# A change to a kernel

A Trainium2 kernel in raw Bass. Each change is traced through the code before it is run; then its result is given, and at the end why.

## The inputs

The reference program's inputs, by name, type and shape:

~~~text
L0_attn_x: float32 [8, 256, 256]
L0_attn_w_qkv: float32 [768, 256]
L0_attn_w_lr: float32 [6, 256]
L0_attn_w_o: float32 [256, 256]
L0_attn_w0: float32 [2, 128, 128]
L0_attn_w1: float32 [2, 128, 128]
L0_attn_w2: float32 [2, 128, 128]
L0_attn_o_norm_w: float32 [128]
L0_ffn_gate_w: float32 [16, 256]
L0_ffn_w13: float32 [16, 352, 256]
L0_ffn_w2: float32 [16, 256, 176]
L0_ffn_sw13: float32 [704, 256]
L0_ffn_sw2: float32 [256, 352]
L0_c: float32 [8, 256]
L0_wmod: float32 [256, 1536]
~~~

## The kernel

This version passes the check below. Parts that the changes do not touch are left out, as marked.

~~~python
import math
import struct
from contextlib import ExitStack
import concourse.bass as bass
from concourse import mybir
F32 = mybir.dt.float32
F32R = mybir.dt.float32r
BF16 = mybir.dt.bfloat16
ALU = mybir.AluOpType
ACT = mybir.ActivationFunctionType
AX = mybir.AxisListType
P = 128
B, L, D = 8, 256, 256
T = B * L
NT = T // P
TPB = L // P
BLK = 512
NBLK = T // BLK
KC = D // P
NH, HD = 2, 128
QKV = 3 * D
NLR = 3 * NH
NMAT = B * NH * 3
MPG = BLK // P
NGRP = NMAT // MPG
E, I, TOPK = 16, 176, 6
IS = 2 * I
ROWS = E * I + IS
CH = -(-ROWS // P)
CPG = 5
NWG = CH // CPG
EARLY = 2
COMBINE_AT = (3, 8)
LAG = 3
SHARED = -(-IS // P)
assert SHARED * P + E * I == CH * P
WCOLS = KC * 2 * P + D
LN_EPS = 1e-5
L2_EPS = 1e-5
BASE_LR = 0.01
BASE_LR_INV = BASE_LR + math.log(-math.expm1(-BASE_LR))
NS_COEFFS = [(4.0848, -6.8946, 2.927), (3.9505, -6.3029, 2.6377), (3.7418, -5.5913, 2.3037),
             (2.8769, -3.1427, 1.2046), (2.8366, -3.0525, 1.2012)]
NS_STEPS = len(NS_COEFFS)
SA, CA, GA, SB_, CB, GB = range(6)
LG0 = BLK // 4
def as_bf16(v):
    bits = struct.unpack("<I", struct.pack("<f", v))[0]
    bits = (bits + 0x7FFF + ((bits >> 16) & 1)) & 0xFFFF0000
    return struct.unpack("<f", struct.pack("<I", bits))[0]
NS = [tuple(as_bf16(v) for v in abc) for abc in NS_COEFFS]
def build(nc, x_d, c_d, wmod_d, qkvw_d, w02_d, w1_d, wnat_d, wo_d, onw_d, gate_d, ident_d, moew_d, comb_d, out_d):
    ctx = ExitStack()
    with ctx:
        def sem(name):
            return ctx.enter_context(nc.semaphore(name))
        top = [(nc.sbuf_base + 63) // 64 * 64]
        def region(nbytes):
            at = top[0]
            top[0] = at + (nbytes + 63) // 64 * 64
            assert top[0] <= nc.sbuf_usable_end, top[0] - nc.sbuf_usable_end
            return at
        def at(name, shape, dt, offset):
            return nc.alloc_sbuf_tensor_at(name, shape, dt, offset=offset)
        def sb(name, shape, dt):
            n = 1
            for s in shape[1:]:
                n *= s
            return at(name, shape, dt, region(n * (2 if dt == BF16 else 4)))
# ... lines 70 to 89 left out
        X = at("X", [P, NMAT, P], BF16, R_q)
        WT = at("WT", [P, NMAT, P], F32, R_kT)
# ... lines 92 to 99 left out
        def carve(start, names):
            made, where = [], start
            for name, shape, dt in names:
                n = 2 if dt == BF16 else 4
                for s in shape[1:]:
                    n *= s
                made.append(at(name, shape, dt, where))
                where += (n + 31) // 32 * 32
            return made, where
# ... lines 109 to 123 left out
        (XT, Ar, Br), end = carve(R_tmp, [
            ("XT", [P, NMAT, P], BF16), ("Ar", [P, 2, BLK], BF16), ("Br", [P, 2, BLK], BF16)])
# ... lines 126 to 143 left out
        aI = sb("aI", [P, NS_STEPS, P], BF16)
# ... lines 145 to 192 left out
        banks = [ctx.enter_context(nc.psum_tensor(f"ps{i}", [P, 2 * BLK], F32)) for i in range(4)]
        def bank(i):
            return banks[i // 2][:, (i % 2) * BLK:(i % 2 + 1) * BLK]
        S = {n: sem(n) for n in (
            "ld_xa", "ld_xb", "ld_xc", "ld_mod", "ld_mod2", "ld_id", "ld_qkv", "ld_c", "ld_wn", "ld_w", "ld_raw0", "ld_raw1", "st_out",
            "const", "silu_c", "mod_ps", "mod_sb", "mod_ok", "ga_ps", "ga_sb", "ga_ok", "wo_ok", "st_ga", "ld_ga", "wog_ok", "wn_ss", "wn_ok",
            "stat1", "agg1", "var1", "rs_ok", "xn_ok", "tr_ps", "h1_ok", "h1_hi", "h1_lo", "qw_hi", "qw_lo",
            "qkv_ps", "qk_sb", "v_sb", "sq_ok", "ss_ok", "nrm_k", "nrm_q", "nrm_e", "nrm_ok", "sc_k", "sc_q", "at_ps", "at_sb_a", "at_sb_v",
            "lr_z", "lr_e", "lr_c", "lr_ok",
            "up_ps", "sig", "b_sg", "b_u", "b_ds", "b_dhb", "b_hid", "b_t", "b_dg", "b_kl", "b_vl", "dw_ps", "dw_sb",
            "xb_ok", "f_ss", "g_sq", "f_s7",
            "f_ps", "f_sum", "f_norm", "f_b", "f_inv", "x_init", "t0_ps", "t0_a", "t0_v", "t_ps", "t_sb", "a_ps", "a_sb", "b_ps", "b_sb", "x_ps", "x_sb",
            "w_ok", "wt_ps", "wt_sb", "wsq_ok", "rss_ok", "rsq_ok", "ws_pow", "ws_chain", "ws_pool", "w_scale", "w_scale_p",
            "gh_ps", "g_ok", "gh_ok", "o_ps", "o_ok", "osq_ok", "oss_ps", "oss_v", "rr_ok", "y_ps", "x1a", "x1_ok",
            "x1t_ps", "x1t_ok", "stat2", "agg2", "var2", "rs2_ok", "xn2_ok", "tr2_ps", "h2_ok", "hi_ok", "lo_ok",
            "lg_ps", "rt", "rt_sub", "rt_ex", "cmb_ok", "cmb_ps", "combT_ok", "st_comb", "ld_cw0", "ld_cw1", "ld_cw2",
            "w_hi", "w_prep", "e_up", "e_sg", "e_a", "e_p", "e_hi", "e_lo", "e_dn", "y_acc")}
        WIDE = 4
        def scaled(b):
            return (S["w_scale"], b + 1) if b < 2 else (S["w_scale_p"], b - 1)
        block = ctx.enter_context(nc.Block())
        def bc(ap, n):
            return ap.to_broadcast(list(ap.shape[:-1]) + [n])
        def gate_ps(i):
            return up_bank(i)[:, :, 0, :]
        def hid_ps(i):
            return up_bank(i)[:, :, 1, :]
        def up_bank(i):
            return banks[i][:, :].rearrange("p (m g d) -> p m g d", m=4, g=2)
        def dh_ps(i):
            return bank(4 + i).rearrange("p (m d) -> p m d", d=P)
        def xt_ps(m):
            return bank(6 + m % 2).bitcast(BF16)[:, 0:BLK].rearrange("p (a d) -> p a d", d=P)
        FIRST_T = [4, 5, 2, 3, 4, 5, 6, 7, 6, 7, 6, 7]
        TURN_AT = {0: 6, 1: 7, 2: 8, 5: 9, 8: 10, 9: 11}
        def first_xt_ps(g):
            return bank(FIRST_T[g]).bitcast(BF16)[:, 0:BLK].rearrange("p (a d) -> p a d", d=P)
        def frob_ps(b):
            return bank(1)[:, 0:6] if b == B - 2 else bank(7)[:, 3 * P:3 * P + 6]
        NU = NWG * NBLK * CPG
        def unit(n):
            wg, blk, c = n // (NBLK * CPG), n // CPG % NBLK, n % CPG
            return wg, blk, c, slice(blk * BLK, (blk + 1) * BLK)
        def is_shared(n):
            return unit(n)[0] * CPG + unit(n)[2] < SHARED
# ... lines 238 to 245 left out
        def gate_bank(n):
            return bank((2, 4, 0)[n % 3])
        def lin_bank(n):
            return bank((3, 5, 1)[n % 3])
        def comb_ps(half, i):
            n = COMBINE_AT[half] + 1
            return (gate_bank(n), lin_bank(n))[i][0:E, :]
        @block.sync
        def _(sp):
            sp.dma_start(cT[:, :, :], c_d).then_inc(S["ld_c"], 16)
            sp.dma_start(x[:, 0:4, :], x_d[:, 0:4, :]).then_inc(S["ld_xa"], 16)
            sp.dma_start(x[:, 4:8, :], x_d[:, 4:8, :]).then_inc(S["ld_xb"], 16)
            sp.dma_start(x[:, 8:, :], x_d[:, 8:, :]).then_inc(S["ld_xc"], 16)
            sp.dma_start(w02[:, :, :], w02_d).then_inc(S["ld_w"], 16)
            sp.dma_start(w1s[:, :, :], w1_d).then_inc(S["ld_w"], 16)
            sp.dma_start(gatew[:, :, :], gate_d).then_inc(S["ld_w"], 16)
            gate_rows = comb_d[0]
            sp.wait_ge(S["ga_ok"], 4)
            sp.dma_start(gate_rows.rearrange("(b d) -> b d", d=D), garow[:, :]).then_inc(S["st_ga"], 16)
            sp.wait_ge(S["st_ga"], 16)
            for h in range(NH):
                sp.dma_start(wog[:, :, h, :], gate_rows.partition_broadcast(P).rearrange("p (b d) -> p b d", d=D)).then_inc(S["ld_ga"], 16)
            sp.wait_ge(S["dw_ps"], B)
            def weights(j):
                if j >= 2:
                    sp.wait_ge(S["w_prep"], j - 1)
                sp.dma_start(raw[:, j % 2, :], moew_d[:, j, :]).then_inc(S[f"ld_raw{j % 2}"], 16)
            for j in range(CPG):
                weights(j)
            for n in range(NU):
                wg, blk, c, tok = unit(n)
                for half in range(2):
                    if n == half * (NBLK // 2) * CPG:
                        sp.wait_ge(S["ld_ga"], 16 * NH)
                        sp.wait_ge(S["combT_ok"], 2 * (half + 1))
                        cols = slice(half * T // 2, (half + 1) * T // 2)
                        sp.dma_start(comb_d[:, cols], combT[:, cols]).then_inc(S["st_comb"], 16)
                        sp.wait_ge(S["st_comb"], 16 * (half + 1))
                if n in turn:
                    k = turn[n]
                    if k >= 3:
                        sp.wait_ge(S["e_p"], routed[k - 3] + 1)
                    else:
                        sp.wait_ge(S["y_ps"], NT)
                    for e, p0, p1 in pieces[k]:
                        sp.dma_start(cw[p0:p1, k % 3, :], comb_d[e, tok].partition_broadcast(p1 - p0)).then_inc(S[f"ld_cw{k % 3}"], 16)
                step = n % (NBLK * CPG) - 4
                if step >= 0 and step % 2 == 0 and step // 2 < CPG and wg + 1 < NWG:
                    weights((wg + 1) * CPG + step // 2)
            for i in range(NBLK):
                for c in range(KC):
                    sp.wait_ge(S["y_acc"], 2 * KC * ((NWG - 1) * NBLK + i) + 2 * (c + 1))
                    sp.dma_start(out_d[:, c, i * BLK:(i + 1) * BLK], x1T[:, c, i * BLK:(i + 1) * BLK]).then_inc(S["st_out"], 16)
            sp.wait_ge(S["st_out"], 16 * NBLK * KC)
        @block.gpsimd
        def _(po):
# ... lines 302 to 305 left out
            def inverse_deviation(blk):
                po.wait_ge(S["var1"], blk + 1)
                po.tensor_tensor(rstd[:, blk * 4:blk * 4 + 4], var2[:, blk * 4:blk * 4 + 4], mhalf[:, :], ALU.pow).then_inc(S["rs_ok"], 1)
            def h1_low(b):
                po.wait_ge(S["h1_hi"], b + 1)
                if b >= 2:
                    po.wait_ge(S["qkv_ps"], TPB * (b - 1))
                po.tensor_tensor(h1lo[:, b % 2, :, :], h1T[:, b % 2, :, :], h1hi[:, b % 2, :, :].bitcast(F32), ALU.subtract).then_inc(S["h1_lo"], 1)
# ... lines 314 to 335 left out
            def frobenius(b):
                m = slice(6 * b, 6 * b + 6)
                po.wait_ge(S["f_sum"], b + 1)
                po.tensor_tensor(fnb[:, m], fsum[:, m], half[:, 0:6], ALU.pow).then_inc(S["f_norm"], 1)
                po.wait_ge(S["f_norm"], b + 1)
                po.tensor_scalar(fnb[:, m], fnb[:, m], 1e-7, None, ALU.add).then_inc(S["f_b"], 1)
            def key_rates(b):
                i, t = b % 2, b * TPB
                if b >= 2:
                    po.wait_ge(S["dw_ps"], b - 1)
                for h in range(NH):
                    for dst, j in ((kl0, 0), (kl2, 2)):
                        out = dst[i][:, :, :].rearrange("p (t h) d -> p t h d", h=NH)[:, :, h, :]
                        po.tensor_tensor(out, qk[:, NH + h, t:t + TPB, :], bc(lr[:, t:t + TPB, 3 * h + j:3 * h + j + 1], P),
                                         ALU.mult).then_inc(S["b_kl"], 1)
            def gate_slope(b):
                po.wait_ge(S["b_u"], b + 1)
                po.tensor_tensor(u[:, :, :], s_sb[b % 2][:, :, :], u[:, :, :], ALU.subtract).then_inc(S["b_ds"], 1)
# ... lines 354 to 364 left out
            def split_weights(j):
                wg, c = divmod(j, CPG)
                if c == 0:
                    if wg == 0:
                        po.wait_ge(S["x_init"], B)
                        po.wait_ge(S["dw_ps"], B)
                    elif wg == 1:
                        po.wait_ge(S["y_ps"], NT)
                        po.wait_ge(S["tr2_ps"], B)
                    else:
                        po.wait_ge(S["e_dn"], (wg - 1) * NBLK * CPG)
                po.wait_ge(S[f"ld_raw{j % 2}"], 16 * (j // 2 + 1))
                po.tensor_copy(whi[wg % 2][:, c, :], raw[:, j % 2, :]).then_inc(S["w_hi"], 1)
                po.wait_ge(S["w_hi"], j + 1)
                po.tensor_tensor(wlo[wg % 2][:, c, :], raw[:, j % 2, :], whi[wg % 2][:, c, :].bitcast(F32),
                                 ALU.subtract).then_inc(S["w_prep"], 1)
            for j in range(CPG):
                split_weights(j)
            po.wait_ge(S["wo_ok"], 1)
            po.wait_ge(S["ld_ga"], 16 * NH)
            for b in range(B):
                po.tensor_tensor(wog[:, b, :, :], wog[:, b, :, :], woT[:, :, :], ALU.mult).then_inc(S["wog_ok"], 1)
            def row_roots(b):
                m = slice(6 * b, 6 * b + 6)
                po.wait_ge(S["rss_ok"], b + 1)
                po.tensor_tensor(rowsn[:, m], rows[:, m], half[:, 0:6], ALU.pow).then_inc(S["ws_pow"], 1)
            for g in range(NGRP):
                if g == NGRP - 2:
                    row_roots(0)
                po.wait_ge(S["x_sb"], NGRP * (NS_STEPS - 1) + g + 1)
                wv = dw[:, g * MPG:(g + 1) * MPG, :]
                po.tensor_tensor(wv, wv, X[:, g * MPG:(g + 1) * MPG, :], ALU.add).then_inc(S["w_ok"], 1)
            def row_scales(b):
                m = slice(6 * b, 6 * b + 6)
                if b < WIDE:
                    po.wait_ge(S["rss_ok"], b + 1)
                else:
                    po.wait_ge(S["rsq_ok"], 6 * (b - WIDE + 1))
                po.tensor_tensor(rowsn[:, m], rows[:, m], half[:, 0:6], ALU.pow).then_inc(S["ws_pool"], 1)
                po.wait_ge(S["ws_pool"], 3 * b - 5)
                po.tensor_scalar(rowsi[:, m], rowsn[:, m], L2_EPS, None, ALU.add).then_inc(S["ws_pool"], 1)
                po.wait_ge(S["ws_pool"], 3 * b - 4)
                po.tensor_tensor(rowsn[:, m], rowsi[:, m], mone[:, :], ALU.pow).then_inc(S["ws_pool"], 1)
                po.wait_ge(S["ws_pool"], 3 * b - 3)
                po.tensor_tensor(wsc[:, b, :], rowsn[:, m], wnorm[:, :], ALU.mult).then_inc(S["w_scale_p"], 1)
# ... lines 410 to 422 left out
        def _(ac):
# ... lines 424 to 430 left out
            def h1_out(b):
                ac.wait_ge(S["tr_ps"], b + 1)
                if b >= 2:
                    ac.wait_ge(S["h1_lo"], b - 1)
                for c in range(KC):
                    ac.activation(h1T[:, b % 2, c, :], bank(b % 2)[:, c * L:(c + 1) * L], ACT.Identity,
                                  scale=modc[:, CA, c, b:b + 1], bias=modc[:, SA, c, b:b + 1]).then_inc(S["h1_ok"], 1)
                ac.wait_ge(S["h1_ok"], KC * (b + 1))
                if b >= 2:
                    ac.wait_ge(S["qkv_ps"], TPB * (b - 1))
                ac.activation(h1hi[:, b % 2, :, :], h1T[:, b % 2, :, :], ACT.Copy).then_inc(S["h1_hi"], 1)
            def turned_out(blk, kind):
                for h in range(NH):
                    n = blk * 6 + kind * NH + h
                    ac.wait_ge(S["at_ps"], n + 1)
                    dst = (vT, kT)[kind]
                    ac.activation(dst[:, h, blk * BLK:(blk + 1) * BLK], bank(2 + n % 2), ACT.Copy).then_inc(S["at_sb_a"], 1)
            def sigmoid(b):
                i = b % 2
                ac.wait_ge(S["up_ps"], b + 1)
                if b >= 2:
                    ac.wait_ge(S["b_ds"], b - 1)
                ac.activation(s_sb[i][:, :, :], gate_ps(i), ACT.Sigmoid, bias=zero[:, :]).then_inc(S["sig"], 1)
# ... lines 454 to 457 left out
            for t in range(NT + 5):
# ... lines 459 to 482 left out
                if t == NT:
                    sigmoid(0)
                    ac.wait_ge(S["lr_z"], 2)
                    ac.activation(lra[:, :, :], lra[:, :, :], ACT.Exp, scale=-1.0, bias=zero[:, :]).then_inc(S["lr_e"], 1)
            ac.wait_ge(S["lr_ok"], 1)
            def sum_out(b):
                ac.wait_ge(S["f_ps"], b + 1)
                ac.activation(fsum[:, 6 * b:6 * b + 6], frob_ps(b), ACT.Copy).then_inc(S["f_sum"], 1)
            def first_turned(g):
                ac.wait_ge(S["t0_ps"], g + 1)
                ac.activation(XT[:, g * MPG:(g + 1) * MPG, :], first_xt_ps(g), ACT.Copy).then_inc(S["t0_a"], 1)
            def grads_out(b):
                for h in range(NH):
                    m = b * 6 + h * 3
                    if h == 0:
                        ac.wait_ge(S["dw_ps"], b + 1)
                    ac.activation(dw[:, m:m + 3, :], bank(6 + h)[:, 0:3 * P].rearrange("p (a d) -> p a d", d=P),
                                  ACT.Copy).then_inc(S["dw_sb"], 1)
            def grad_squares(b):
                ac.wait_ge(S["xb_ok"], b + 1)
                for m in range(b * 6, b * 6 + 6):
                    if m:
                        ac.wait_ge(S["f_ss"], m)
                    ac.activation(junk[:, :], X[:, m, :], ACT.Square, bias=zero[:, :], accum_out=fss[:, m:m + 1]).then_inc(S["f_ss"], 1)
            for b in range(B):
# ... lines 508 to 512 left out
                for tl in range(TPB):
                    for h in range(NH):
                        ac.activation(vl1[i][:, tl * NH + h, :], v[:, h, t + tl, :], ACT.Copy,
                                      scale=lr[:, t + tl, 3 * h + 1:3 * h + 2]).then_inc(S["b_vl"], 1)
                if b >= 2:
                    grad_squares(b - 2)
# ... lines 519 to 530 left out
            def row_squares(b):
                ac.wait_ge(S["w_ok"], (6 * b + 5) // MPG + 1)
                if b >= 2:
                    ac.wait_ge(S["rss_ok"], b - 1)
                ac.activation(wsq[b % 2][:, :, :], dw[:, 6 * b:6 * b + 6, :], ACT.Square, bias=zero[:, :]).then_inc(S["wsq_ok"], 1)
            for r in range(NGRP * NS_STEPS + 2):
                n = r
                if n < NGRP * NS_STEPS:
                    ac.wait_ge(S["a_ps"], n + 1)
                    if n >= 2:
                        ac.wait_ge(S["b_sb"], n - 1)
                    ac.activation(Ar[:, n % 2, :], bank(n % 2), ACT.Copy, scale=NS[n // NGRP][1]).then_inc(S["a_sb"], 1)
                if TURN_AT.get(r - 1, 1) % 2 == 0:
                    first_turned(TURN_AT[r - 1])
                if r == 3:
                    sum_out(B - 1)
                n = r - 2
                if n >= 0:
                    g = n % NGRP
                    ac.wait_ge(S["x_ps"], n + 1)
                    ac.activation(X[:, g * MPG:(g + 1) * MPG, :], bank(4 + n % 2).rearrange("p (a d) -> p a d", d=P),
                                  ACT.Copy).then_inc(S["x_sb"], 1)
                if r == NGRP * NS_STEPS - 2:
                    row_squares(0)
            row_squares(1)
            def exponentials(half):
                tiles = slice(half * (NT // 2), (half + 1) * (NT // 2))
                ac.wait_ge(S["rt_sub"], half + 1)
                ac.activation(ex[:, tiles, :], ex[:, tiles, :], ACT.Exp, bias=zero[:, :]).then_inc(S["rt_ex"], 1)
            def combine_out(half):
                ac.wait_ge(S["cmb_ps"], half + 1)
                for i in range(2):
                    blk = 2 * half + i
                    ac.activation(combT[:, blk * BLK:(blk + 1) * BLK], comb_ps(half, i), ACT.Copy).then_inc(S["combT_ok"], 1)
            def gate_out(b):
                ac.wait_ge(S["gh_ps"], b + 1)
                ac.wait_ge(*scaled(b))
                if b >= 2:
                    ac.wait_ge(S["gh_ok"], NH * (b - 1))
                for h in range(NH):
                    ac.activation(g_sb[:, b % 2, h, :], bank(2)[:, h * L:(h + 1) * L], ACT.Silu,
                                  scale=wsc[:, b, 3 * h:3 * h + 1], bias=zero[:, :]).then_inc(S["g_ok"], 1)
            def summed_squares(b):
                ac.wait_ge(S["w_ok"], (6 * b + 5) // MPG + 1)
                for m in range(6 * b, 6 * b + 6):
                    if m > 6 * WIDE:
                        ac.wait_ge(S["rsq_ok"], m - 6 * WIDE)
                    ac.activation(junk[:, :], dw[:, m, :], ACT.Square, bias=zero[:, :], accum_out=rows[:, m:m + 1]).then_inc(S["rsq_ok"], 1)
# ... lines 579 to 581 left out
            for s in range(B + 1):
                if s >= 1:
                    ac.wait_ge(S["x1t_ps"], s)
                    ac.activation(x1T[:, :, (s - 1) * L:s * L], bank(6).rearrange("p (c t) -> p c t", c=KC), ACT.Copy).then_inc(S["x1t_ok"], 1)
                if s < B:
                    b = s
# ... lines 588 to 596 left out
                if b >= 0:
# ... lines 598 to 600 left out
                    for c in range(KC):
                        ac.activation(h2T[:, c, tok], bank(1)[:, c * L:(c + 1) * L], ACT.Identity,
                                      scale=modc[:, CB, c, b:b + 1], bias=modc[:, SB_, c, b:b + 1]).then_inc(S["h2_ok"], 1)
                    ac.wait_ge(S["h2_ok"], KC * (b + 1))
                    ac.wait_ge(S["rsq_ok"], 6 * (min(B, b + 6) - WIDE))
                    ac.activation(h2hi[:, :, tok], h2T[:, :, tok], ACT.Copy).then_inc(S["hi_ok"], 1)
                for b in {0: (4, 5), 1: (6,), 2: (7,)}.get(s, ()):
                    summed_squares(b)
            def high(n):
                ac.wait_ge(S["e_p"], n + 1)
                if n >= 4:
                    ac.wait_ge(S["e_dn"], n - 3)
                ac.activation(ahi[:, n % 4, :], pm[:, n % 3, :], ACT.Copy).then_inc(S["e_hi"], 1)
# ... lines 614 to 626 left out
        def _(pe_):
            mm = pe_.matmul
            def modulation(js):
                for j in js:
                    for c in range(KC):
                        for kc in range(KC):
                            last = mm(bank(3)[:, (j * KC + c) * B:(j * KC + c + 1) * B],
                                      wmod[:, kc, j * D + c * P:j * D + (c + 1) * P], scT[:, kc, :], start=(kc == 0), stop=(kc == KC - 1))
                last.then_inc(S["mod_ps"], 1)
            def xn_turned(b):
                pe_.wait_ge(S["xn_ok"], TPB * (b + 1))
                if b >= 2:
                    pe_.wait_ge(S["h1_ok"], KC * (b - 1))
                for c in range(KC):
                    for tl in range(TPB):
                        last = pe_.transpose(bank(b % 2)[:, c * L + tl * P:c * L + (tl + 1) * P], xn[:, (b * TPB + tl) % 4, c * P:(c + 1) * P], ident[:, :])
                last.then_inc(S["tr_ps"], 1)
# ... lines 644 to 729 left out
            def frob_sums(b):
                if b < B - 1:
                    pe_.wait_ge(S["f_ss"], 6 * (b + 1))
                else:
                    pe_.wait_ge(S["f_s7"], 1)
                mm(frob_ps(b), ones[:, :], fss[:, 6 * b:6 * b + 6], start=True, stop=True).then_inc(S["f_ps"], 1)
            def first_turn(g):
                pe_.wait_ge(S["x_init"], (4 * g + 3) // 6 + 1)
                for before in range(g):
                    if FIRST_T[before] == FIRST_T[g]:
                        pe_.wait_ge(S["t0_v" if before % 2 else "t0_a"], before // 2 + 1)
                if g == 6:
                    pe_.wait_ge(S["dw_sb"], NH * B)
                elif g >= 9:
                    pe_.wait_ge(S["t_sb"], {9: 2, 10: 5, 11: 6}[g])
                for a in range(MPG):
                    last = pe_.transpose(first_xt_ps(g)[:, a, :], X[:, g * MPG + a, :], identb[:, :])
                last.then_inc(S["t0_ps"], 1)
            pe_.wait_ge(S["const"], 7 + NS_STEPS)
            for b in range(1, B + 1):
                if b < B:
                    fast_up(b)
                if b >= 3:
                    pe_.wait_ge(S["dw_sb"], NH * (b - 1))
                    if b >= 4:
                        pe_.wait_ge(S["f_sum"], b - 3)
                    frob_sums(b - 3)
                if b == B:
                    pe_.wait_ge(S["b_dg"], B)
                    for g in range(3):
                        first_turn(g)
                    pe_.wait_ge(S["f_sum"], B - 2)
                grads(b - 1)
            frob_sums(B - 2)
            for g in range(3, 6):
                first_turn(g)
            NR = NGRP * NS_STEPS
            def weights_turned(g):
                pe_.wait_ge(S["w_ok"], g + 1)
                if g >= 2:
                    pe_.wait_ge(S["wt_sb"], g - 1)
                else:
                    pe_.wait_ge(S["t_sb"], NR - NGRP)
                for a in range(MPG):
                    last = pe_.transpose(bank(6 + g % 2)[:, a * P:(a + 1) * P], dw[:, g * MPG + a, :], ident[:, :])
                last.then_inc(S["wt_ps"], 1)
            for r in range(NR + 4):
                n = r
                if n < NR:
                    g = n % NGRP
                    if n >= NGRP:
                        pe_.wait_ge(S["t_sb"], n + 1 - NGRP)
                    else:
                        pe_.wait_ge(S["t0_v" if n % 2 else "t0_a"], n // 2 + 1)
                    if n >= 2:
                        pe_.wait_ge(S["a_sb"], n - 1)
                    elif n == 1:
                        pe_.wait_ge(S["f_sum"], B - 1)
                    for a in range(MPG):
                        XTm = XT[:, g * MPG + a, :]
                        last = mm(bank(n % 2)[:, a * P:(a + 1) * P], XTm, XTm, start=True, stop=True)
                    last.then_inc(S["a_ps"], 1)
                n = r - 1
                if 0 <= n < NR:
                    pe_.wait_ge(S["a_sb"], n + 1)
                    if n >= 2:
                        pe_.wait_ge(S["b_sb"], n - 1)
                    else:
                        pe_.wait_ge(S["t0_v" if n else "t0_a"], 2)
                    for a in range(MPG):
                        Am = Ar[:, n % 2, a * P:(a + 1) * P]
                        last = mm(bank(2 + n % 2)[:, a * P:(a + 1) * P], Am, Am, start=True, stop=True)
                    last.then_inc(S["b_ps"], 1)
                n = r - 2
                if 0 <= n < NR:
                    g = n % NGRP
                    pe_.wait_ge(S["b_sb"], n + 1)
                    if n >= 2:
                        pe_.wait_ge(S["x_sb"], n - 1)
                    else:
                        pe_.wait_ge(S["t0_v" if n else "t0_a"], 3)
                    for a in range(MPG):
                        o = bank(4 + n % 2)[:, a * P:(a + 1) * P]
                        Xm = X[:, g * MPG + a, :]
                        mm(o, aI[:, n // NGRP, :], Xm, start=True, stop=False)
                        last = mm(o, Br[:, n % 2, a * P:(a + 1) * P], Xm, start=False, stop=True)
                    last.then_inc(S["x_ps"], 1)
                n = r - 3
                if 0 <= n < NR - NGRP:
                    g, m = n % NGRP, NGRP + n
                    pe_.wait_ge(S["x_sb"], n + 1)
                    if n >= 2:
                        pe_.wait_ge(S["t_sb"], n - 1)
                    if n in (0, 6):
                        pe_.wait_ge(S["t0_a"], 5 if n == 0 else 6)
                    elif n in (1, 3, 7):
                        if n == 1:
                            pe_.wait_ge(S["f_sum"], B)
                        pe_.wait_ge(S["t0_v"], {1: 4, 3: 5, 7: 6}[n])
                    for a in range(MPG):
                        last = pe_.transpose(xt_ps(m)[:, a, :], X[:, g * MPG + a, :], identb[:, :])
                    last.then_inc(S["t_ps"], 1)
                if r in TURN_AT:
                    first_turn(TURN_AT[r])
                if r == 2:
                    pe_.wait_ge(S["t0_v"], 4)
                    frob_sums(B - 1)
                n = r - 4
                if NR - NGRP <= n < NR - 2:
                    weights_turned(n % NGRP)
            def gate_hidden(b):
                if b >= 1:
                    pe_.wait_ge(S["gh_ok"], NH * b)
                else:
                    pe_.wait_ge(S["b_sb"], NR)
                pe_.wait_ge(S["wt_sb"], (6 * b + 5) // MPG + 1)
                for h in range(NH):
                    for o, j in ((bank(2), 0), (bank(3), 2)):
                        last = mm(o[:, h * L:(h + 1) * L], WT[:, b * 6 + 3 * h + j, :], qT[:, h, b * L:(b + 1) * L], start=True, stop=True)
                last.then_inc(S["gh_ps"], 1)
            def outputs(b):
                pe_.wait_ge(S["gh_ok"], NH * (b + 1))
                if b >= 1:
                    pe_.wait_ge(S["o_ok"], NH * b)
                for h in range(NH):
                    last = mm(bank(4)[:, h * L:(h + 1) * L], WT[:, b * 6 + 3 * h + 1, :], gh[:, b % 2, h, :], start=True, stop=True)
                last.then_inc(S["o_ps"], 1)
# ... lines 857 to 865 left out
                    for kc in range(KC):
                        cols = slice(kc * 2 * P + part * P, kc * 2 * P + (part + 1) * P)
                        hi, lo = whi[wg % 2][:, c, cols], wlo[wg % 2][:, c, cols]
                        for k, (w_, a_) in enumerate(((hi, h2hi), (lo, h2hi), (hi, h2lo))):
                            last = mm(o, w_, a_[:, kc, tok], start=(kc == 0 and k == 0), stop=(kc == KC - 1 and k == 2))
                last.then_inc(S["e_up"], 1)
            gate_hidden(0)
            for g in range(NGRP - 2, NGRP):
                weights_turned(g)
            pe_.wait_ge(S["x_sb"], NR)
            outputs(0)
            for s in range(B + 2):
                if s >= B - 1 and s - (B - 1) < EARLY:
                    up(s - (B - 1))
                if s + 1 < B:
                    gate_hidden(s + 1)
                b = s
                if b < B:
                    pe_.wait_ge(S["osq_ok"], b + 1)
# ... lines 885 to 944 left out
            def combine_turned(half):
                pe_.wait_ge(S["cmb_ok"], half + 1)
                n = COMBINE_AT[half] + 1
                if n >= 3:
                    pe_.wait_ge(S["e_p"], n - 2)
                for i in range(2):
                    for a in range(4):
                        last = pe_.transpose(comb_ps(half, i)[:, a * P:(a + 1) * P], cmb[:, half * (NT // 2) + 4 * i + a, :], ident[:, :])
                last.then_inc(S["cmb_ps"], 1)
# ... lines 954 to 964 left out
        def _(ve):
# ... lines 966 to 971 left out
            def stats(blk):
                for t in range(blk * 4, blk * 4 + 4):
                    ve.bn_stats(st[:, t, :], x[:, t, :]).then_inc(S["stat1"], 1)
                for t in range(blk * 4, blk * 4 + 4):
                    ve.wait_ge(S["stat1"], t + 1)
                    ve.bn_aggr(mv[:, t, :], st[:, t, :]).then_inc(S["agg1"], 1)
                ve.wait_ge(S["agg1"], 4 * (blk + 1))
                ve.tensor_scalar(var2[:, blk * 4:blk * 4 + 4], mv[:, blk * 4:blk * 4 + 4, 1], LN_EPS, None, ALU.add).then_inc(S["var1"], 1)
            def normalise(b):
                ve.wait_ge(S["rs_ok"], b * TPB // 4 + 1)
                if b >= 2:
                    ve.wait_ge(S["tr_ps"], b - 1)
                for t in range(b * TPB, (b + 1) * TPB):
                    ve.tensor_scalar(xn[:, t % 4, :], x[:, t, :], mv[:, t, 0:1], rstd[:, t:t + 1], ALU.subtract, ALU.mult).then_inc(S["xn_ok"], 1)
            def gate_of(dst, src, mag, sign, done, base):
                ve.scalar_tensor_tensor(out=mag, in0=src, scalar=-1.0, in1=src, op0=ALU.mult, op1=ALU.max).then_inc(done, 1)
                ve.tensor_scalar(sign, src, 0.0, 2.0, ALU.is_ge, ALU.mult).then_inc(done, 1)
                ve.wait_ge(done, base + 2)
                ve.tensor_scalar(mag, mag, 0.25, None, ALU.max).then_inc(done, 1)
                ve.wait_ge(done, base + 3)
                ve.scalar_tensor_tensor(out=dst, in0=sign, scalar=-1.0, in1=mag, op0=ALU.add, op1=ALU.mult).then_inc(done, 1)
            def q_out(blk):
                for h in range(NH):
                    n = blk * 6 + 2 * NH + h
                    ve.wait_ge(S["at_ps"], n + 1)
                    ve.tensor_copy(qT[:, h, blk * BLK:(blk + 1) * BLK], bank(2 + n % 2)).then_inc(S["at_sb_v"], 1)
# ... lines 998 to 1060 left out
            def through_gate(b):
                i = b % 2
                ve.wait_ge(S["sig"], b + 1)
                if b >= 2:
                    ve.wait_ge(S["dw_ps"], b - 1)
                if b >= 1:
                    ve.wait_ge(S["b_dg"], b)
                ve.tensor_tensor(sg[:, :, :], s_sb[i][:, :, :], gate_ps(i), ALU.mult).then_inc(S["b_sg"], 1)
                ve.wait_ge(S["b_sg"], b + 1)
                ve.scalar_tensor_tensor(out=u[:, :, :], in0=s_sb[i][:, :, :], scalar=-1.0, in1=sg[:, :, :], op0=ALU.add, op1=ALU.mult).then_inc(S["b_u"], 1)
                ve.tensor_tensor(hid[i][:, :, :], sg[:, :, :], hid_ps(i), ALU.mult).then_inc(S["b_hid"], 1)
                ve.tensor_tensor(dhb[i][:, :, :], sg[:, :, :], dh_ps(i), ALU.mult).then_inc(S["b_dhb"], 1)
# ... lines 1073 to 1082 left out
            def step(ins):
                nonlocal n_c
                n_c += 1
                ins.then_inc(S["lr_c"], 1)
                ve.wait_ge(S["lr_c"], n_c)
# ... lines 1088 to 1097 left out
            def cast_grads(b):
                ve.wait_ge(S["dw_sb"], NH * (b + 1))
                ve.tensor_copy(X[:, b * 6:b * 6 + 6, :], dw[:, b * 6:b * 6 + 6, :]).then_inc(S["xb_ok"], 1)
            def x_init(b):
                m = slice(6 * b, 6 * b + 6)
                ve.wait_ge(S["f_b"], b + 1)
                ve.reciprocal(finv[:, m], fnb[:, m]).then_inc(S["f_inv"], 1)
                ve.wait_ge(S["f_inv"], b + 1)
                ve.tensor_tensor(X[:, m, :], X[:, m, :], bc(finv[:, m].rearrange("p (a o) -> p a o", o=1), P), ALU.mult).then_inc(S["x_init"], 1)
            def first_turned(g):
                ve.wait_ge(S["t0_ps"], g + 1)
                ve.tensor_copy(XT[:, g * MPG:(g + 1) * MPG, :], first_xt_ps(g)).then_inc(S["t0_v"], 1)
            for b in range(B):
                i = b % 2
# ... lines 1112 to 1129 left out
            ve.wait_ge(S["g_sq"], 1)
            ve.tensor_reduce(fss[:, 6 * (B - 1):], gsq[:, :, :], AX.X, ALU.add).then_inc(S["f_s7"], 1)
            first_turned(5)
            NR = NGRP * NS_STEPS
            n_w = 0
            def wstep(ins):
                nonlocal n_w
                n_w += 1
                ins.then_inc(S["ws_chain"], 1)
                ve.wait_ge(S["ws_chain"], n_w)
            def row_sums(b):
                ve.wait_ge(S["wsq_ok"], b + 1)
                ve.tensor_reduce(rows[:, 6 * b:6 * b + 6], wsq[b % 2][:, :, :], AX.X, ALU.add).then_inc(S["rss_ok"], 1)
            def row_scales(b):
                m = slice(6 * b, 6 * b + 6)
                ve.wait_ge(S["ws_pow"], b + 1)
                wstep(ve.tensor_scalar(rowsi[:, m], rowsn[:, m], L2_EPS, None, ALU.add))
                wstep(ve.reciprocal(rowsn[:, m], rowsi[:, m]))
                ve.wait_ge(S["wn_ok"], 1)
                ve.tensor_tensor(wsc[:, b, :], rowsn[:, m], wnorm[:, :], ALU.mult).then_inc(S["w_scale"], 1)
            for r in range(NR + 5):
                if r in (3, 6):
                    x_init(B - 2 if r == 3 else B - 1)
                if TURN_AT.get(r - 1, 0) % 2:
                    first_turned(TURN_AT[r - 1])
                n = r - 1
                if 0 <= n < NR:
                    ve.wait_ge(S["b_ps"], n + 1)
                    if n >= 2:
                        ve.wait_ge(S["x_ps"], n - 1)
                    _, b_, c_ = NS[n // NGRP]
                    ve.scalar_tensor_tensor(out=Br[:, n % 2, :], in0=bank(2 + n % 2), scalar=c_ / (b_ * b_), in1=Ar[:, n % 2, :],
                                            op0=ALU.mult, op1=ALU.add).then_inc(S["b_sb"], 1)
                n = r - 3
                if 0 <= n < NR - NGRP:
                    g, m = n % NGRP, NGRP + n
                    ve.wait_ge(S["t_ps"], n + 1)
                    ve.tensor_copy(XT[:, g * MPG:(g + 1) * MPG, :], xt_ps(m)).then_inc(S["t_sb"], 1)
                n = r - 5
                if n >= NR - NGRP:
                    g = n % NGRP
                    ve.wait_ge(S["wt_ps"], g + 1)
                    ve.tensor_copy(WT[:, g * MPG:(g + 1) * MPG, :], bank(6 + g % 2).rearrange("p (a d) -> p a d", d=P)).then_inc(S["wt_sb"], 1)
                if r == NR:
                    row_sums(0)
                if r == NR + 2:
                    row_scales(0)
            n_r = 0
            def rstep(ins):
                nonlocal n_r
                n_r += 1
                ins.then_inc(S["rt"], 1)
                ve.wait_ge(S["rt"], n_r)
            def col(ap, tiles):
                return bc(ap[:, tiles].rearrange("p (t o) -> p t o", o=1), E)
            def route_scores(half):
                tiles = slice(half * (NT // 2), (half + 1) * (NT // 2))
                lg = bank(7)[:, LG0:LG0 + NT * E].rearrange("p (t e) -> p t e", e=E)[:, tiles, :]
                ve.wait_ge(S["lg_ps"], (half + 1) * (B // 2))
                rstep(ve.tensor_reduce(mx[:, tiles], lg, AX.X, ALU.max))
                ve.tensor_tensor(ex[:, tiles, :], lg, col(mx, tiles), ALU.subtract).then_inc(S["rt_sub"], 1)
            def route_probs(half):
                tiles = slice(half * (NT // 2), (half + 1) * (NT // 2))
                ve.wait_ge(S["rt_ex"], half + 1)
                rstep(ve.tensor_reduce(sm[:, tiles], ex[:, tiles, :], AX.X, ALU.add))
                rstep(ve.reciprocal(sm[:, tiles], sm[:, tiles]))
                ve.memset(pe[:, tiles, E:E + 2], -1.0)
                rstep(ve.tensor_tensor(pe[:, tiles, 0:E], ex[:, tiles, :], col(sm, tiles), ALU.mult))
            def route_top(half):
                tiles = slice(half * (NT // 2), (half + 1) * (NT // 2))
                for t in range(tiles.start, tiles.stop):
                    ins = ve.max(top8[:, t, :], pe[:, t, 0:E])
                rstep(ins)
                rstep(ve.memset(top8[:, tiles, TOPK:8], -1.0))
                for t in range(tiles.start, tiles.stop):
                    ins = ve.match_replace(rep[:, t, :], top8[:, t, :], pe[:, t, :], -1.0)
                rstep(ins)
                rstep(ve.tensor_scalar(msk[:, tiles, :], rep[:, tiles, 0:E], -1.0, None, ALU.is_equal))
            def route_combine(half):
                tiles = slice(half * (NT // 2), (half + 1) * (NT // 2))
                rstep(ve.tensor_tensor(cmb[:, tiles, :], pe[:, tiles, 0:E], msk[:, tiles, :], ALU.mult))
                rstep(ve.tensor_reduce(sm[:, tiles], cmb[:, tiles, :], AX.X, ALU.add))
                rstep(ve.tensor_scalar(sm[:, tiles], sm[:, tiles], 1e-20, None, ALU.add))
                rstep(ve.reciprocal(mx[:, tiles], sm[:, tiles]))
                ve.tensor_tensor(cmb[:, tiles, :], cmb[:, tiles, :], col(mx, tiles), ALU.mult).then_inc(S["cmb_ok"], 1)
            def low_part(b):
                tok = slice(b * L, (b + 1) * L)
                ve.wait_ge(S["hi_ok"], b + 1)
                ve.tensor_tensor(h2lo[:, :, tok], h2T[:, :, tok], h2hi[:, :, tok].bitcast(F32), ALU.subtract).then_inc(S["lo_ok"], 1)
            def gate_hidden(b):
                ve.wait_ge(*scaled(b))
                if b >= 2:
                    ve.wait_ge(S["o_ps"], b - 1)
                for h in range(NH):
                    ve.wait_ge(S["g_ok"], NH * b + h + 1)
                    ve.scalar_tensor_tensor(out=gh[:, b % 2, h, :], in0=bank(3)[:, h * L:(h + 1) * L], scalar=wsc[:, b, 3 * h + 2:3 * h + 3],
                                            in1=g_sb[:, b % 2, h, :], op0=ALU.mult, op1=ALU.mult).then_inc(S["gh_ok"], 1)
# ... lines 1227 to 1276 left out
            def low(n):
                ve.wait_ge(S["e_hi"], n + 1)
                if n >= 3:
                    ve.wait_ge(S["e_dn"], n - 2)
                ve.tensor_tensor(alo[:, n % 3, :], pm[:, n % 3, :], ahi[:, n % 4, :].bitcast(F32), ALU.subtract).then_inc(S["e_lo"], 1)
            def add_y(q):
                blk = q % NBLK
                ve.wait_ge(S["e_dn"], (q + 1) * CPG)
                for c in range(KC):
                    for i in range(BLK // L):
                        b = blk * (BLK // L) + i
                        y = x1T[:, c, b * L:(b + 1) * L]
                        ve.scalar_tensor_tensor(out=y, in0=bank(6 + c)[:, i * L:(i + 1) * L], scalar=modc[:, GB, c, b:b + 1], in1=y,
                                                op0=ALU.mult, op1=ALU.add).then_inc(S["y_acc"], 1)
# ... lines 1291 to 1324 left out
def kernel(**inputs):
# ... lines 1326 to 1329 left out
    def parts(m, n):
        return np.ascontiguousarray(m.reshape(n, m.shape[0] // n, *m.shape[1:]).swapaxes(0, 1))
# ... lines 1332 to 1357 left out
    args = [nc.dram_tensor(f"in_{k}", v.shape, mybir.dt.from_np(v.dtype), kind="ExternalInput").ap() for k, v in arrays.items()]
    out = nc.dram_tensor("out_0", (P, KC, T), F32, kind="ExternalOutput").ap()
    comb = nc.dram_tensor("combine", (E, T), F32).ap()
# ... lines 1361 to 1365 left out
~~~

## The check

Each version is built for the chip and then run in the instruction-level simulator with its race detector on. The run must end, and the outputs must be finite and agree with the reference within bounds. A version can fail by a data race, a semaphore race, a deadlock, NaN or inf, wrong values, a read of memory that it has not written, or a refusal by the build. The simulator fills memory that was never written with NaN and refuses most reads of bytes that still belong to an earlier tile. The race detector takes semaphore waits and drains, with what follows from them, as order. Queue order serves between TensorE's matmuls and transposes, except in the row-tile case below; on another engine it does not order a compute instruction's write after an earlier compute instruction's read, whatever the distance. It also counts as data races, when nothing orders them, two engines on one PSUM bank and 32-partition quadrant, reads included; two matmuls from different row tiles of one tiling mode into one bank and quadrant; and two Pool instructions in which different Q7 cores both read or both write the same 16 partitions, the cores being counted from each operand's start partition. A wait on an engine's compute instruction covers its earlier compute instructions. Most reads of SBUF or PSUM bytes last written under another tensor's name are refused, padding included.

## Change 1, to the kernel above

~~~diff
--- before.py
+++ after.py
@@ -201,7 +201,7 @@
             "lr_z", "lr_e", "lr_c", "lr_ok",
             "up_ps", "sig", "b_sg", "b_u", "b_ds", "b_dhb", "b_hid", "b_t", "b_dg", "b_kl", "b_vl", "dw_ps", "dw_sb",
             "xb_ok", "f_ss", "g_sq", "f_s7",
-            "f_ps", "f_sum", "f_norm", "f_b", "f_inv", "x_init", "t0_ps", "t0_a", "t0_v", "t_ps", "t_sb", "a_ps", "a_sb", "b_ps", "b_sb", "x_ps", "x_sb",
+            "f_ps", "f_sum", "f_norm", "f_b", "f_inv", "x_init", "t0_ps", "t0_a", "t0_v", "t_ps", "t_sb", "xt_ld0", "xt_ld1", "xt_ld2", "xt_ld3", "a_ps", "a_sb", "b_ps", "b_sb", "x_ps", "x_sb", "x_sv",
             "w_ok", "wt_ps", "wt_sb", "wsq_ok", "rss_ok", "rsq_ok", "ws_pow", "ws_chain", "ws_pool", "w_scale", "w_scale_p",
             "gh_ps", "g_ok", "gh_ok", "o_ps", "o_ok", "osq_ok", "oss_ps", "oss_v", "rr_ok", "y_ps", "x1a", "x1_ok",
             "x1t_ps", "x1t_ok", "stat2", "agg2", "var2", "rs2_ok", "xn2_ok", "tr2_ps", "h2_ok", "hi_ok", "lo_ok",
@@ -225,6 +225,15 @@
             return bank(6 + m % 2).bitcast(BF16)[:, 0:BLK].rearrange("p (a d) -> p a d", d=P)
         FIRST_T = [4, 5, 2, 3, 4, 5, 6, 7, 6, 7, 6, 7]
         TURN_AT = {0: 6, 1: 7, 2: 8, 5: 9, 8: 10, 9: 11}
+        BY_DMA = range(13, NGRP * (NS_STEPS - 1), 2)
+        ON_PE = [n for n in range(NGRP * (NS_STEPS - 1)) if n not in BY_DMA]
+        ON_VECTOR = range(16, NGRP * (NS_STEPS - 1), 6)
+        def turned_by(n):
+            k = (n - BY_DMA.start) // 2
+            return (S[f"xt_ld{k % 4}"], 16 * (k // 4 + 1)) if n in BY_DMA else (S["t_sb"], ON_PE.index(n) + 1)
+        def made(n):
+            vector = len([k for k in ON_VECTOR if k <= n])
+            return (S["x_sv"], vector) if n in ON_VECTOR else (S["x_sb"], n + 1 - vector)
         def first_xt_ps(g):
             return bank(FIRST_T[g]).bitcast(BF16)[:, 0:BLK].rearrange("p (a d) -> p a d", d=P)
         def frob_ps(b):
@@ -272,6 +281,12 @@
                 sp.dma_start(raw[:, j % 2, :], moew_d[:, j, :]).then_inc(S[f"ld_raw{j % 2}"], 16)
             for j in range(CPG):
                 weights(j)
+            for n in BY_DMA:
+                g = n % NGRP
+                if n >= BY_DMA.start + 8:
+                    sp.wait_ge(*turned_by(n - 8))
+                sp.wait_ge(*made(n))
+                sp.dma_start_transpose(XT[:, g * MPG:(g + 1) * MPG, :], X[:, g * MPG:(g + 1) * MPG, :]).then_inc(turned_by(n)[0], 16)
             for n in range(NU):
                 wg, blk, c, tok = unit(n)
                 for half in range(2):
@@ -391,7 +406,7 @@
             for g in range(NGRP):
                 if g == NGRP - 2:
                     row_roots(0)
-                po.wait_ge(S["x_sb"], NGRP * (NS_STEPS - 1) + g + 1)
+                po.wait_ge(*made(NGRP * (NS_STEPS - 1) + g))
                 wv = dw[:, g * MPG:(g + 1) * MPG, :]
                 po.tensor_tensor(wv, wv, X[:, g * MPG:(g + 1) * MPG, :], ALU.add).then_inc(S["w_ok"], 1)
             def row_scales(b):
@@ -545,7 +560,7 @@
                 if r == 3:
                     sum_out(B - 1)
                 n = r - 2
-                if n >= 0:
+                if n >= 0 and n not in ON_VECTOR:
                     g = n % NGRP
                     ac.wait_ge(S["x_ps"], n + 1)
                     ac.activation(X[:, g * MPG:(g + 1) * MPG, :], bank(4 + n % 2).rearrange("p (a d) -> p a d", d=P),
@@ -769,7 +784,7 @@
                 if g >= 2:
                     pe_.wait_ge(S["wt_sb"], g - 1)
                 else:
-                    pe_.wait_ge(S["t_sb"], NR - NGRP)
+                    pe_.wait_ge(S["t_sb"], len(ON_PE))
                 for a in range(MPG):
                     last = pe_.transpose(bank(6 + g % 2)[:, a * P:(a + 1) * P], dw[:, g * MPG + a, :], ident[:, :])
                 last.then_inc(S["wt_ps"], 1)
@@ -778,7 +793,7 @@
                 if n < NR:
                     g = n % NGRP
                     if n >= NGRP:
-                        pe_.wait_ge(S["t_sb"], n + 1 - NGRP)
+                        pe_.wait_ge(*turned_by(n - NGRP))
                     else:
                         pe_.wait_ge(S["t0_v" if n % 2 else "t0_a"], n // 2 + 1)
                     if n >= 2:
@@ -805,7 +820,7 @@
                     g = n % NGRP
                     pe_.wait_ge(S["b_sb"], n + 1)
                     if n >= 2:
-                        pe_.wait_ge(S["x_sb"], n - 1)
+                        pe_.wait_ge(*made(n - 2))
                     else:
                         pe_.wait_ge(S["t0_v" if n else "t0_a"], 3)
                     for a in range(MPG):
@@ -815,11 +830,11 @@
                         last = mm(o, Br[:, n % 2, a * P:(a + 1) * P], Xm, start=False, stop=True)
                     last.then_inc(S["x_ps"], 1)
                 n = r - 3
-                if 0 <= n < NR - NGRP:
-                    g, m = n % NGRP, NGRP + n
-                    pe_.wait_ge(S["x_sb"], n + 1)
-                    if n >= 2:
-                        pe_.wait_ge(S["t_sb"], n - 1)
+                if n in ON_PE:
+                    g, m = n % NGRP, ON_PE.index(n)
+                    pe_.wait_ge(*made(n))
+                    if m >= 2:
+                        pe_.wait_ge(S["t_sb"], m - 1)
                     if n in (0, 6):
                         pe_.wait_ge(S["t0_a"], 5 if n == 0 else 6)
                     elif n in (1, 3, 7):
@@ -872,7 +887,7 @@
             gate_hidden(0)
             for g in range(NGRP - 2, NGRP):
                 weights_turned(g)
-            pe_.wait_ge(S["x_sb"], NR)
+            pe_.wait_ge(*made(NR - 1))
             outputs(0)
             for s in range(B + 2):
                 if s >= B - 1 and s - (B - 1) < EARLY:
@@ -1160,10 +1175,15 @@
                     _, b_, c_ = NS[n // NGRP]
                     ve.scalar_tensor_tensor(out=Br[:, n % 2, :], in0=bank(2 + n % 2), scalar=c_ / (b_ * b_), in1=Ar[:, n % 2, :],
                                             op0=ALU.mult, op1=ALU.add).then_inc(S["b_sb"], 1)
+                n = r - 2
+                if n in ON_VECTOR:
+                    g = n % NGRP
+                    ve.wait_ge(S["x_ps"], n + 1)
+                    ve.tensor_copy(X[:, g * MPG:(g + 1) * MPG, :], bank(4 + n % 2).rearrange("p (a d) -> p a d", d=P)).then_inc(S["x_sv"], 1)
                 n = r - 3
-                if 0 <= n < NR - NGRP:
-                    g, m = n % NGRP, NGRP + n
-                    ve.wait_ge(S["t_ps"], n + 1)
+                if n in ON_PE:
+                    g, m = n % NGRP, ON_PE.index(n)
+                    ve.wait_ge(S["t_ps"], m + 1)
                     ve.tensor_copy(XT[:, g * MPG:(g + 1) * MPG, :], xt_ps(m)).then_inc(S["t_sb"], 1)
                 n = r - 5
                 if n >= NR - NGRP:
~~~

### Trace

1. Hunks in order.
 - Semaphores: `xt_ld0`..`xt_ld3` and `x_sv` are new.
 - Helpers: `BY_DMA`, `ON_PE`, `ON_VECTOR`, `turned_by`, `made`.
 - SP: a loop of `dma_start_transpose` from X to XT (SBUF, bf16, `[128,4,128]`), placed between the first five `weights(j)` and the main loop.
 - Pool: the `w_ok` wait goes through `made`.
 - ACT: skips the X copies of `ON_VECTOR`.
 - PE: `weights_turned` waits `len(ON_PE)`; the A product waits `turned_by(n - NGRP)`; the X product waits `made(n - 2)`; transposes run only for `ON_PE`, with banks 6 and 7 indexed by m; `outputs(0)` waits `made(NR - 1)`.
 - DVE: new X copies from bank 4, and XT copies only for `ON_PE`.

2. Numbers. NMAT = 48, MPG = 4, NGRP = 12, NR = 60. `BY_DMA` = 13, 15, ..., 47, which is 18 values. `ON_PE` = 0..12 and 14, 16, ..., 46, which is 13 + 17 = 30. `ON_VECTOR` = 16, 22, 28, 34, 40, 46, all even, so all lie in `ON_PE`. DMA turns only odd groups; the vector copies only write even groups (4 and 10).

3. Do the counts of `made` match the increments? ACT copies 60 − 6 = 54 times. `made(59)` = `x_sb` 60 − 6 = 54, the final value. `made(17)` = 18 − 1 = 17, and ACT's 17th copy is n = 17 (0..15 are 16 copies, then 17). `made(46)` = `x_sv` 6, the last. Pool's `made(48+g)` is `x_sb` 43 + g. Each semaphore has one incrementing engine in the printed code. The counts hold.

4. DMA semaphores. k = (n−13)//2. n = 13 gives `xt_ld0` at 16; n = 21 gives k = 4, `xt_ld0` at 32; n = 47 gives k = 17, `xt_ld1` at 80. k = 1, 5, 9, 13, 17 are five increments of 16, so 80 is reached. Could two transfers in flight share a semaphore? The Trainium skill's DMA page warns that partial completions can then fill the count. `sp.wait_ge(*turned_by(n - 8))` for n ≥ 21 waits on the same semaphore's previous full count before reissuing, so at most one per semaphore flies. PE's wait for 16·(k//4+1) can be met only by completed transfers. No semaphore race.

5. Transposes in flight together: up to four, all issued from SP. The same page puts the corruption between different descriptor streams and counts the transposes of SP as one. No other DMA transpose is printed; the plain loads need no separation.

6. Legality of the transpose: bf16, 128 partitions, SBUF destination, HWDGE engine, group offsets of 1024 bytes from bases aligned to at least 32. Both shapes are `[128,4,128]`. Transposing the 512 columns in blocks of 128, or reversing the axes, gives out[d,a,p] = in[p,a,d], which is what the four PE transposes made. Whether the builder takes three-dimensional operands there is not shown; nothing printed contradicts it.

7. DMA writes XT: is the old XT read done? Take n = 13, group 1. Readers of the old XT are PE's A matmuls of n = 13 (r = 13). SP waits `made(13)` = `x_sb` 14. ACT's 14th copy follows `x_ps` 14, which PE issues at r = 15 after those matmuls, and matmuls complete in order. The DVE write of XT group 1 (`t_sb` 2) precedes the A matmul by PE's `turned_by(1)`. The new readers at r = 25 wait `turned_by(13)`. The last, n = 47, is read at r = 59 after `xt_ld1` ≥ 80. Closed in both directions.

8. DMA reads X: source and overwriting. X group 1 from n = 13 is written before `x_sb` 14. The next writer is ACT for n = 25, after `x_ps` 26; PE reaches that after the A matmul of 25, which waited for DMA 13. Group 11 at n = 59 likewise follows `xt_ld1` 80. No overwrite while reading.

9. The X product of n reads X of n − 12, while its own wait now names only n − 2, possibly on the other semaphore. Is n − 12 still covered? For n = 28, n − 12 = 16 was a vector copy: PE's transpose of 16 waited `made(16)` = `x_sv` 1 at r = 19. For n = 25, PE waited DMA 13, which SP issued after `made(13)`. For n = 30, PE's transpose of 18 waited `made(18)` = `x_sb` 18. Each group is covered by its turn.

10. DVE copy of X at n = 16, r = 18. It waits `x_ps` 17; source is bank 4, fp32, destination bf16 SBUF: legal, with one PSUM input. Reads of old X[4] are the X product of 16 itself and the transpose of n = 4, both earlier on PE. PE writes bank 4 next for n = 18, after `made(16)`. ACT's read of bank 4 for n = 14 came before PE's n = 16 write by `made(14)`. No collision, and the write after ACT's copy of n = 4 is ordered through PE. ACT's later writes of these groups, n = 52 and 58, follow the A waits on `t_sb` for the transposes of 40 and 46.

11. ACT loses some `x_ps` waits. Do its other writes need them? `Ar[n % 2]` waits `b_sb` n − 1, which implies that PE and DVE finished with `Ar` of n − 2: DVE's `b_sb` follows `b_ps`. Bank n % 2 is guarded by `a_ps` and `a_sb`. Nothing there depended on the removed waits.

12. Banks 6 and 7. For n ≤ 12, m = n, the same parity as before. From 14 on, m = 13, 14, ..., 29 alternates strictly. PE waits `t_sb` ≥ m − 1, so m − 2's copy is done: m = 13 in bank 7 waits for 12 copies, the last in that bank being m = 11. `first_turn` waits of `t_sb` 2, 5, 6 and the `t0` waits concern n ≤ 7, unchanged. `weights_turned(0)` at r = 52 waits 30, the last DVE copy (n = 46, DVE r = 49). Good.

13. Deadlock over the vector copy? At DVE r = 18: `b_ps` 18 (PE r = 18), then `x_ps` 17 (PE r = 18, needing `b_sb` 17 from DVE r = 17), then r − 3 = 15 is not on PE. PE at r = 19 transposes 16 after `x_sv` 1, which needs only r = 18 work. PE at r = 20 waits `made(16)` again. Last: n = 46, DVE r = 48, PE r = 49. No cycle.

14. Deadlock over SP? Before the new loop SP needs `w_prep` 1..3 for j = 2..4. Pool gives these in `split_weights` after `x_init` = 8 and `dw_ps` = 8; `x_init(7)` is at DVE r = 6, long before PE r = 25 first needs a DMA. These Pool steps need only `ld_raw` loads already issued. The loop itself waits on X up to n = 47, available without the main loop: Pool's `wog` needs `ld_ga`, issued earlier. The `weights` of group 1 come later and feed only the expert phase. SP is not on a cycle.

15. Tail. Pool reads X after `made(48+g)`, all ACT copies. `outputs(0)` overwrites bank 4 after `x_sb` 54, which covers n = 58. Later tenants of XT's memory follow PE's A reads, which waited for every DMA. Five more semaphores bring the list to about 160, against the 256 on the core, of which some are reserved. Whether a left-out line still waits for an old `x_sb` or `t_sb` total cannot be seen.

16. Weighing: no printed access is unordered and no wait is unreachable. The riskiest new access is the DMA write of XT; `sp.wait_ge(*made(n))` closes it against old readers and `pe_.wait_ge(*turned_by(n - NGRP))` against new ones. The remainder is the builder's handling of the transpose operand. A pass is forecast.

Verdict before the run: it passes the check (chance of passing: 83 in 100).

### Result

The version passed the check. It also gave the right result on a Trainium2 chip.

## Why change 1 passed

A near version was refused by the build:

~~~text
ValueError: I-672 (InstTensorTensor): ins[1], tensor 'ps2', is in PSUM, which the Pool engine (nc.gpsimd) cannot read or write, and the compiler refuses it. Issue this instruction on nc.vector or nc.scalar, or give it a tensor in SBUF
  line 1394, in kernel: build(nc, *args, comb, out)
  line 316, in build: @block.gpsimd
  line 407, in _: po.tensor_tensor(Xg, Xg, bank(5).rearrange("p (a d) -> p a d", d=P), ALU.add).then_inc(S["x_sp"], 1)
~~~

From that version to this one (the hunks that bear on the fault; 4 others are left out):

~~~diff
--- before.py
+++ after.py
@@ -226,20 +226,13 @@
         FIRST_T = [4, 5, 2, 3, 4, 5, 6, 7, 6, 7, 6, 7]
         TURN_AT = {0: 6, 1: 7, 2: 8, 5: 9, 8: 10, 9: 11}
-        ON_POOL = range(21, NGRP * (NS_STEPS - 1), 2)
+        BY_DMA = range(13, NGRP * (NS_STEPS - 1), 2)
+        ON_PE = [n for n in range(NGRP * (NS_STEPS - 1)) if n not in BY_DMA]
+        ON_VECTOR = range(16, NGRP * (NS_STEPS - 1), 6)
+        def turned_by(n):
+            k = (n - BY_DMA.start) // 2
+            return (S[f"xt_ld{k % 4}"], 16 * (k // 4 + 1)) if n in BY_DMA else (S["t_sb"], ON_PE.index(n) + 1)
         def made(n):
-            on_pool = len([k for k in ON_POOL if k <= n])
-            return (S["x_sp"], on_pool) if n in ON_POOL else (S["x_sb"], n + 1 - on_pool)
-        ON_ACT = range(22, NGRP * (NS_STEPS - 1), 3)
-        def copied(n):
-            on_act = len([k for k in ON_ACT if k <= n])
-            return (S["t_sa"], on_act) if n in ON_ACT else (S["t_sb"], n + 1 - on_act)
-        def held(n):
-            times = 1.0
-            for k in range(n % NGRP, n, NGRP):
-                times = times * NS[k // NGRP][0] if k in ON_POOL else 1.0
-            return times
-        LATER = 20
-        def turned_now(r):
-            return [n for n in (r - 3, r - 4) if 0 <= n < NGRP * (NS_STEPS - 1) and (n < LATER) == (n == r - 3)]
+            vector = len([k for k in ON_VECTOR if k <= n])
+            return (S["x_sv"], vector) if n in ON_VECTOR else (S["x_sb"], n + 1 - vector)
         def first_xt_ps(g):
             return bank(FIRST_T[g]).bitcast(BF16)[:, 0:BLK].rearrange("p (a d) -> p a d", d=P)
@@ -289,4 +282,10 @@
             for j in range(CPG):
                 weights(j)
+            for n in BY_DMA:
+                g = n % NGRP
+                if n >= BY_DMA.start + 8:
+                    sp.wait_ge(*turned_by(n - 8))
+                sp.wait_ge(*made(n))
+                sp.dma_start_transpose(XT[:, g * MPG:(g + 1) * MPG, :], X[:, g * MPG:(g + 1) * MPG, :]).then_inc(turned_by(n)[0], 16)
             for n in range(NU):
                 wg, blk, c, tok = unit(n)
@@ -399,15 +398,6 @@
             po.wait_ge(S["wo_ok"], 1)
             po.wait_ge(S["ld_ga"], 16 * NH)
-            def gated_out(b):
+            for b in range(B):
                 po.tensor_tensor(wog[:, b, :, :], wog[:, b, :, :], woT[:, :, :], ALU.mult).then_inc(S["wog_ok"], 1)
-            for k, n in enumerate(ON_POOL):
-                g = n % NGRP
-                Xg = X[:, g * MPG:(g + 1) * MPG, :]
-                po.wait_ge(S["x_ps"], n + 1)
-                po.tensor_tensor(Xg, Xg, bank(5).rearrange("p (a d) -> p a d", d=P), ALU.add).then_inc(S["x_sp"], 1)
-                if k % 2 and k // 2 < B:
-                    gated_out(k // 2)
-            for b in range(len(ON_POOL) // 2, B):
-                gated_out(b)
             def row_roots(b):
                 m = slice(6 * b, 6 * b + 6)
@@ -573,14 +561,9 @@
                     sum_out(B - 1)
                 n = r - 2
-                if n >= 0 and n not in ON_POOL:
+                if n >= 0 and n not in ON_VECTOR:
                     g = n % NGRP
                     ac.wait_ge(S["x_ps"], n + 1)
                     ac.activation(X[:, g * MPG:(g + 1) * MPG, :], bank(4 + n % 2).rearrange("p (a d) -> p a d", d=P),
-                                  ACT.Copy, scale=held(n)).then_inc(S["x_sb"], 1)
-                for n in turned_now(r):
-                    if n in ON_ACT:
-                        g = n % NGRP
-                        ac.wait_ge(S["t_ps"], n + 1)
-                        ac.activation(XT[:, g * MPG:(g + 1) * MPG, :], xt_ps(NGRP + n), ACT.Copy).then_inc(S["t_sa"], 1)
+                                  ACT.Copy).then_inc(S["x_sb"], 1)
                 if r == NGRP * NS_STEPS - 2:
                     row_squares(0)
@@ -811,5 +794,5 @@
                     g = n % NGRP
                     if n >= NGRP:
-                        pe_.wait_ge(*copied(n - NGRP))
+                        pe_.wait_ge(*turned_by(n - NGRP))
                     else:
                         pe_.wait_ge(S["t0_v" if n % 2 else "t0_a"], n // 2 + 1)
@@ -1190,12 +1173,16 @@
                     if n >= 2:
                         ve.wait_ge(S["x_ps"], n - 1)
-                    a_, b_, c_ = NS[n // NGRP]
-                    ve.scalar_tensor_tensor(out=Br[:, n % 2, :], in0=bank(2 + n % 2), scalar=c_ / (b_ * b_) * (a_ if n in ON_POOL else 1.0), in1=Ar[:, n % 2, :],
+                    _, b_, c_ = NS[n // NGRP]
+                    ve.scalar_tensor_tensor(out=Br[:, n % 2, :], in0=bank(2 + n % 2), scalar=c_ / (b_ * b_), in1=Ar[:, n % 2, :],
                                             op0=ALU.mult, op1=ALU.add).then_inc(S["b_sb"], 1)
-                for n in turned_now(r):
-                    if n in ON_ACT:
-                        continue
-                    g, m = n % NGRP, NGRP + n
-                    ve.wait_ge(S["t_ps"], n + 1)
+                n = r - 2
+                if n in ON_VECTOR:
+                    g = n % NGRP
+                    ve.wait_ge(S["x_ps"], n + 1)
+                    ve.tensor_copy(X[:, g * MPG:(g + 1) * MPG, :], bank(4 + n % 2).rearrange("p (a d) -> p a d", d=P)).then_inc(S["x_sv"], 1)
+                n = r - 3
+                if n in ON_PE:
+                    g, m = n % NGRP, ON_PE.index(n)
+                    ve.wait_ge(S["t_ps"], m + 1)
                     ve.tensor_copy(XT[:, g * MPG:(g + 1) * MPG, :], xt_ps(m)).then_inc(S["t_sb"], 1)
                 n = r - 5
~~~

Two places carry the risk. The first is which engine empties the X product's PSUM bank. Banks 4 and 5 are the halves of `ps2`, and in this version the X product there is read only by ACT and, for `ON_VECTOR`, by `ve.tensor_copy(X[...], bank(4 + n % 2)...)`. Both engines may read PSUM.

The near version's `po.tensor_tensor(Xg, Xg, bank(5)..., ALU.add)` put `ps2` into a Pool instruction as `ins[1]`, for `ON_POOL` from 21 in steps of 2. The build stopped at I-672. The rule is in the message, and the Trainium skill's PSUM page says the same of GpSimd. Here the one printed Pool instruction that still reads X, `po.tensor_tensor(wv, wv, X[...], ALU.add)`, has SBUF operands only.

The second risk is the DMA that writes XT behind the engines. `sp.wait_ge(*made(n))` holds it until X is new, which also implies that the old XT was read. `pe_.wait_ge(*turned_by(n - NGRP))` holds the next reader for the full count, and the wait on `turned_by(n - 8)` keeps one transfer per semaphore in flight. What dropping one of these waits would cause is not run.

The trace in hindsight. The forecast was right. Step 10 settles the engine and operand question that sank the near version; steps 4, 7 and 9 close the DMA's semaphores, the XT accesses and the indirect cover of n − 12. One estimate is off: step 15's "about 160" semaphores. The printed list has 145 names before the change and 150 after it. The other recounted values hold: 18 DMA turns, 30 PE turns, 54 `x_sb` increments, 80 on `xt_ld1`. Step 6 left open whether the builder takes the three-dimensional transpose; the pass settles that, and the chip result settles the layout there. Step 15's remarks on later tenants of XT and on old totals rested on left-out lines; the pass found no fault there.

To carry over. When PSUM evacuation moves to another engine, check first that the engine can read PSUM, then that every wait names the new producer's semaphore and count.
